# A change to a kernel

A Trainium2 kernel in raw Bass. Each change is traced through the code before it is run; then its result is given, and at the end why.

## The inputs

From the reference program:

~~~python
kernel_name = 'mk_pixart_seq_d1_seqx_r4_915f68'
~~~

The reference program's inputs, by name, type and shape:

~~~text
x: float32 [4, 512, 256]
cond_1024: float32 [4, 256]
ctx_768: float32 [4, 512, 192]
L0_xcond_ln1_w: float32 [256]
L0_xcond_ln1_b: float32 [256]
L0_xcond_g1_w: float32 [256, 256]
L0_xcond_g1_b: float32 [256]
L0_xcond_b1_w: float32 [256, 256]
L0_xcond_b1_b: float32 [256]
L0_xcond_ln2_w: float32 [256]
L0_xcond_ln2_b: float32 [256]
L0_xcond_g2_w: float32 [256, 256]
L0_xcond_g2_b: float32 [256]
L0_xcond_b2_w: float32 [256, 256]
L0_xcond_b2_b: float32 [256]
L0_xcond_sa_wq: float32 [256, 1024]
L0_xcond_sa_wkv: float32 [256, 2048]
L0_xcond_sa_wo: float32 [1024, 256]
L0_xcond_sa_bo: float32 [256]
L0_xcond_ca_lnc_w: float32 [192]
L0_xcond_ca_lnc_b: float32 [192]
L0_xcond_ca_wq: float32 [256, 1024]
L0_xcond_ca_wkv: float32 [192, 2048]
L0_xcond_ca_wo: float32 [1024, 256]
L0_xcond_ca_bo: float32 [256]
L0_xcond_ff_w1: float32 [256, 1024]
L0_xcond_ff_b1: float32 [1024]
L0_xcond_ff_w2: float32 [1024, 256]
L0_xcond_ff_b2: float32 [256]
~~~

## The kernel

This version passes the check below. Parts that the changes do not touch are left out, as marked.

~~~python
import concourse.bass as bass
from concourse import mybir
from contextlib import ExitStack
F32 = mybir.dt.float32
F32R = mybir.dt.float32r
ALU = mybir.AluOpType
ACT = mybir.ActivationFunctionType
AX = mybir.AxisListType
NB = 4
N = 512
TT = N // 128
D = 256
KT = D // 128
DC = 192
CK = DC // KT
DH = 64
H = 16
NP = H // 2
FF = 4 * D
FT = FF // 128
EPS = 1e-5
QKV = 3 * 128
WQKV = KT * QKV
WPACK = WQKV + D
PAIRS = 2 * NP * NB
QUADS = PAIRS // 2
FIRST = -4
JOBS = 2 * QUADS
SCALE = DH ** -0.5
LOADS = (5, 7)
def build(nc, x_d, ctx_d, pack_d, cond_d, ada_d, cols_d, ctxln_d, rows_d, w1_d, w2_d, rope_d, out_d):
    stack = ExitStack()
    with stack:
        attention_only = ExitStack()
        def sb(name, shape, dt=F32, where=stack):
            return where.enter_context(nc.sbuf_tensor(name, shape, dt))
        def sem(name):
            return stack.enter_context(nc.semaphore(name))
# ... lines 39 to 57 left out
        def asb(name, shape, dt=F32):
            return sb(name, shape, dt, attention_only)
# ... lines 60 to 84 left out
        w1_lo = sb("w1_lo", [128, KT, FF], F32R)
        w2_hi = sb("w2_hi", [128, FT, D], F32R)
        w2_lo = sb("w2_lo", [128, FT, D], F32R)
        w1_raw = sb("w1_raw", [128, KT, FF])
        w2_raw = sb("w2_raw", [128, FT, D])
        hid = sb("hid", [128, 4, N])
        hid_hi = sb("hid_hi", [128, 4, N], F32R)
        hid_lo = sb("hid_lo", [128, 4, N], F32R)
        ada_w = probs[:, 0:2, :, :].rearrange("p m k d -> p (m k d)")\
            .rearrange("p (m k d) -> p m k d", m=4, k=KT)
        rope_rows = acc[:, 0, 0, 0:2 * TT * 32].rearrange("p (s t f) -> p s t f", s=2, t=TT)
        y = z.rearrange("p t d -> p (t d)").rearrange("p (r n) -> p r n", r=2)
        raw_qk = lo.bitcast(F32)
        ps = stack.enter_context(nc.psum_tensor("ps", [128, 8, N], F32))
        def sum_ps(g):
            return ps[:, 6 if g == PAIRS - 1 else 0, :]
        av_ps = ps[:, 1, :]
        job_ps = (ps[:, 3, :], ps[:, 4, :])
        side_ps = (ps[:, 5, :], ps[:, 6, :])
        last_ps = (ps[:, 7, :], ps[:, 6, :])
        def ln_ps(n, r):
            return ps[:, (6 if n >= LAST - 1 else 2, 7)[r], :]
        def score_ps(i):
            return ps[:, 2 * (i % 2):2 * (i % 2) + 2, :]
        def peak_ps(i):
            return ps[:, 4 + 2 * (i % 2):6 + 2 * (i % 2), :]
        ada_in = sem("ada_in")
        ada2_in = sem("ada2_in")
# ... lines 113 to 136 left out
        rotated = sem("rotated")
# ... lines 138 to 144 left out
        v_kept = sem("v_kept")
# ... lines 146 to 160 left out
        ffw_loaded = sem("ffw_loaded")
        ffw2_loaded = sem("ffw2_loaded")
        ffw_high = sem("ffw_high")
        ffw_split = sem("ffw_split")
# ... lines 165 to 171 left out
        X, C = 0, 1
# ... lines 173 to 175 left out
        order += [(X, b, 1) for b in range(NB)]
        LAST = len(order) - 1
        def norm_of(kind, sublayer, b):
            return NB + b if kind == C else (b, 2 * NB + b, 3 * NB + b)[sublayer]
        norm_at = {n: (2 * n - 5, 2 * n - 5, 2 * n - 5, True) for n in range(1, NB)}
        for b in range(NB):
            norm_at[norm_of(C, 0, b)] = (5 + 4 * b, 6 + 4 * b, 7 + 4 * b, False)
            p = QUADS - 5 + 2 * b
            norm_at[norm_of(X, 1, b)] = (p, p, p, True)
        norm_at[norm_of(X, 2, 0)] = (PAIRS - 5, PAIRS - 4, PAIRS - 3, False)
        norm_at[norm_of(X, 2, 1)] = (PAIRS - 3, PAIRS - 2, PAIRS - 1, False)
        norm_at[norm_of(X, 2, 2)] = (PAIRS - 1, None, None, False)
        stats_in = {at[0]: n for n, at in norm_at.items()}
        rows_in_period = {at[1]: n for n, at in norm_at.items()}
        turned_in = {at[2]: n for n, at in norm_at.items()}
        low_in = {at[2] + 1: n for n, at in norm_at.items() if at[2]}
        bias_in = {at[0] + 3: n for n, at in norm_at.items() if at[1] is not None and order[n][0] == X}
        STATS = 2 * TT + 1
        STEPS = 6
        ADA_STEPS = 4 * KT
        split_in = {8 * w + dp: (w + 1, m) for w in range(NP - 1) for m, dp in enumerate((3, 4, 6, 9))}
        def source(n):
            kind, b, _ = order[n]
            return (x[:, b, :, :], 128) if kind == X else (ctx_in[:, :, :], CK)
        def quad(u):
            w, b = divmod(u, NB)
            return w, b, w // (NP // 2)
        def is_pair(g):
            return 0 <= g < PAIRS
        def is_quad(u):
            return 0 <= u < QUADS
        def is_job(j):
            return 0 <= j < JOBS
        def loads_until(w):
            return 16 * sum(LOADS[i // (NP // 2)] for i in range(w + 1))
        def refine_rstd(eng, n):
            eng.wait_ge(ln_guess, 2 * n + 2)
            eng.tensor_tensor(newton[:, :], rstd[:, :], rstd[:, :], ALU.mult).then_inc(ln_newton, 1)
            eng.wait_ge(ln_newton, STEPS * n + 1)
            eng.tensor_tensor(newton[:, :], newton[:, :], var_eps[:, :], ALU.mult).then_inc(ln_newton, 1)
            eng.wait_ge(ln_newton, STEPS * n + 2)
            eng.tensor_scalar(newton[:, :], newton[:, :], -0.5, 1.5, ALU.mult, ALU.add).then_inc(ln_newton, 1)
            eng.wait_ge(ln_newton, STEPS * n + 3)
            eng.tensor_tensor(rstd[:, :], newton[:, :], rstd[:, :], ALU.mult).then_inc(ln_newton, 1)
            eng.wait_ge(ln_newton, STEPS * n + 4)
            eng.tensor_tensor(newton[:, :], mean_var[:, :, 0], rstd[:, :], ALU.mult).then_inc(ln_newton, 1)
            eng.wait_ge(ln_newton, STEPS * n + 5)
            eng.tensor_scalar(centre[:, :], newton[:, :], -1.0, None, ALU.mult).then_inc(ln_newton, 1)
        def norm_split(eng, n, r):
            kind, b, _ = order[n]
            rows = source(n)[1]
            high, low = (xn_hi, xn_lo) if kind == X else (ctx_hi, ctx_lo)
            eng.wait_ge(ln_scaled, 2 * n + r + 1)
            eng.tensor_tensor(low[0:rows, b, r, :], y[0:rows, r, :], high[0:rows, b, r, :], ALU.subtract)\
               .then_inc(ln_split, 1)
        def low_weights(eng, w, m):
            eng.wait_ge(w_high, 4 * w + m + 1)
            if m < 2:
                for kt in range(KT):
                    c = slice(kt * D, (kt + 1) * D)
                    split = eng.tensor_tensor(w_lo[:, m, c].rearrange("p (e a f) -> p e a f", e=2, a=4),
                                              w_raw[:, m, c].rearrange("p (a e f) -> p e a f", e=2, a=4),
                                              w_hi[:, m, c].rearrange("p (e a f) -> p e a f", e=2, a=4),
                                              ALU.subtract)
                split.then_inc(w_split, 1)
            else:
                eng.tensor_tensor(w_lo[:, m, :], w_raw[:, m, :], w_hi[:, m, :], ALU.subtract)\
                   .then_inc(w_split, 1)
        block = stack.enter_context(nc.Block())
        @block.sync
        def _(sp):
# ... lines 247 to 266 left out
            def load_ctx(b):
                sp.dma_start(ctx_in[:, :, :], ctx_d[b].rearrange("(t p) d -> p t d", p=128)).then_inc(ctx_loaded, 16)
            def land(j):
                u, k = divmod(j, 2)
                sp.wait_ge(rotated, 2 * j + 1)
                for a in range(2):
                    g = 2 * u + a
                    if g >= 4:
                        sp.wait_ge(scored, 4 * (g - 4) + 4)
                    for e in range(2):
                        if a == 0 and e == 1:
                            sp.wait_ge(rotated, 2 * j + 2)
                        for h in range(2):
                            rows = DH * h + 32 * e
# ... lines 281 to 283 left out
            def land_max(g):
                sp.wait_ge(maxed, 4 * g + 4)
                if g == 0:
                    sp.wait_ge(const_ready, 6)
                else:
                    sp.wait_ge(scored, 4 * (g - 1) + 4)
                for h in range(2):
                    sp.dma_start(max_rows[DH * h:DH * h + 1, :].bitcast(F32), neg_max[:, g % 2, h, :])\
                      .then_inc(max_landed, 16)
            sp.dma_start(x[:, 0, :, :], x_d[0].rearrange("(t p) d -> p t d", p=128)).then_inc(x_in[0], 16)
            load_weights(0)
            for b in range(1, NB):
                sp.dma_start(x[:, b, :, :], x_d[b].rearrange("(t p) d -> p t d", p=128)).then_inc(x_in[b], 16)
            load_ctx(0)
            for p in range(FIRST, PAIRS):
                if is_pair(p + 1):
                    land_max(p + 1)
                if is_job(p + 4):
                    land(p + 4)
                if p % 8 == 1 and p // 8 < NP - 1:
                    w = p // 8
                    sp.wait_ge(w_split, 4 * w + 4)
                    load_weights(w + 1)
                n = rows_in_period.get(p)
                if n is not None and order[n][0] == C and order[n][1] + 1 < NB:
                    sp.wait_ge(ln_rows, TT * (n + 1))
                    load_ctx(order[n][1] + 1)
                if p == PAIRS - 6:
                    sp.wait_ge(w_split, 4 * NP)
                    sp.dma_start(w1_raw[:, :, :], w1_d).then_inc(ffw_loaded, 16)
            sp.wait_ge(rotated, 2 * JOBS)
            sp.dma_start(w2_raw[:, :, :], w2_d).then_inc(ffw2_loaded, 16)
            for b in range(NB):
                sp.wait_ge(y_added, b + 1)
                sp.dma_start(out_d[b].rearrange("(t p) d -> p t d", p=128), x[:, b, :, :]).then_inc(stored, 16)
            sp.wait_ge(stored, 16 * NB)
        @block.gpsimd
        def _(pool):
            pool.memset(ident[:, :], 0.0).then_inc(const_ready, 1)
            pool.memset(zero[:, :], 0.0).then_inc(const_ready, 1)
            pool.memset(pick[:, :].bitcast(F32), 1.0).then_inc(const_ready, 1)
# ... lines 325 to 342 left out
            def rotate(j):
                pool.wait_ge(roped, 2 * j + 2)
                if j > 0:
                    pool.wait_ge(landed, 128 * j)
                else:
                    pool.wait_ge(rope_turned, 1)
                pool.tensor_tensor(eo[:, 0, :], tmp[:, 0, 0, :], tmp[:, 1, 1, :], ALU.subtract).then_inc(rotated, 1)
                pool.tensor_tensor(eo[:, 1, :], tmp[:, 0, 1, :], tmp[:, 1, 0, :], ALU.add).then_inc(rotated, 1)
            def add_bias(n):
                b = order[n][1]
                sublayer = sum(1 for kind, _, _ in order[:n] if kind == X) // NB
                pool.wait_ge(ln_rows, TT * (n + 1))
                pool.tensor_tensor(x[:, b, :, :], x[:, b, :, :],
                                   bias_rows[:, sublayer, :].unsqueeze(1).broadcast_to([128, TT, D]),
                                   ALU.add).then_inc(biased, 1)
            def period(p):
                if p in low_in:
                    norm_split(pool, low_in[p], 0)
                    norm_split(pool, low_in[p], 1)
                if is_pair(p):
                    add_probs(p, 1)
                    add_probs(p, 2)
                n = stats_in.get(p)
                if n is not None and norm_at[n][3]:
                    refine_rstd(pool, n)
                if is_pair(p):
                    add_probs(p, 3)
                if n is not None and not norm_at[n][3]:
                    refine_rstd(pool, n)
                if p in split_in:
                    low_weights(pool, *split_in[p])
                if p in bias_in:
                    add_bias(bias_in[p])
                if is_job(p + 4):
                    rotate(p + 4)
            pool.wait_ge(rows_in, 16)
            add_bias(0)
            for p in range(FIRST, PAIRS):
                period(p)
            for n in (LAST - 2, LAST - 1, LAST):
                norm_split(pool, n, 0)
                norm_split(pool, n, 1)
                add_bias(n)
        @block.scalar
        def _(act):
            act.preload_act_table_set("natural_log_exp_and_others")
            act.dma_start(cond[:, :, :], cond_d).then_inc(ada_in, 16)
            act.dma_start(ada_w[:, 0:2, :, :], ada_d[:, 0:2]).then_inc(ada_in, 16)
            act.dma_start(cols[:, :], cols_d).then_inc(cols_in, 16)
# ... lines 392 to 396 left out
            def guess_rstd(n):
                act.wait_ge(ln_step, STATS * (n + 1))
                act.activation(rstd[:, :], var_eps[:, :], ACT.Ln).then_inc(ln_guess, 1)
                act.wait_ge(ln_guess, 2 * n + 1)
                act.activation(rstd[:, :], rstd[:, :], ACT.Exp, scale=-0.5).then_inc(ln_guess, 1)
            def norm_rows(n):
                src, rows = source(n)
                act.wait_ge(ln_newton, STEPS * (n + 1))
                if n > 0:
                    act.wait_ge(ln_split, 2 * n)
                for tt in range(TT):
                    act.activation(z[:, tt, 0:KT * rows], src[:, tt, :], ACT.Identity, bias=centre[:, tt:tt + 1],
                                   scale=rstd[:, tt:tt + 1]).then_inc(ln_rows, 1)
            def norm(n, r):
                kind, b, ada = order[n]
                rows = source(n)[1]
                act.wait_ge(ln_turned, 2 * n + 2)
                if kind == X:
                    scale, shift = ada_scale[:, ada, r, b:b + 1], ada_shift[:, ada, r, b:b + 1]
                else:
                    scale, shift = ctx_ln[:, 0, r:r + 1], ctx_ln[:, 1, r:r + 1]
                high = (xn_hi if kind == X else ctx_hi)[0:rows, b, r, :]
                turned_rows = ln_ps(n, r)[0:rows, :]
                act.activation(y[0:rows, r, :], turned_rows, ACT.Identity, bias=shift, scale=scale)
                act.activation(high, turned_rows, ACT.Identity, bias=shift, scale=scale).then_inc(ln_scaled, 1)
            def split_weights(w, m):
                act.wait_ge(w_loaded, loads_until(w))
                if w > 0:
                    last = NB * w - 1
                    if m == 0:
                        act.wait_ge(projected, 4 * last + 2)
                    elif m == 1:
                        act.wait_ge(projected, 4 * last + 4)
                    elif m == 2:
                        act.wait_ge(v_projected, 2 * last + 2)
                    else:
                        act.wait_ge(o_projected, 2 * last + 2)
                if m < 2:
                    for kt in range(KT):
                        c = slice(kt * D, (kt + 1) * D)
                        copied = act.copy(w_hi[:, m, c].rearrange("p (e a f) -> p e a f", e=2, a=4),
                                          w_raw[:, m, c].rearrange("p (a e f) -> p e a f", e=2, a=4))
                    copied.then_inc(w_high, 1)
                else:
                    act.copy(w_hi[:, m, :], w_raw[:, m, :]).then_inc(w_high, 1)
            def exp(g, i):
                act.wait_ge(scored, 4 * g + i + 1)
                if g > 0:
                    act.wait_ge(averaged, 4 * (g - 1) + i + 1)
                    act.wait_ge(added, 3 * (g - 1) + max(i, 1))
                act.activation(probs[:, i, :, :], score_ps(i), ACT.Exp, scale=SCALE).then_inc(exped, 1)
            def guess_inverse(g):
                act.wait_ge(summed, g + 1)
                if g > 0:
                    act.wait_ge(inverted, g)
                act.activation(inv[:, :], sum_ps(g), ACT.Ln).then_inc(logged, 1)
                act.wait_ge(logged, g + 1)
                act.activation(inv[:, :], inv[:, :], ACT.Exp, scale=-1.0).then_inc(guessed, 1)
            def high_qk(g):
                act.wait_ge(landed, 128 * (2 * (g // 2) + 2))
                if g >= 2:
                    act.wait_ge(scored, 4 * (g - 2) + 4)
                act.copy(hi[:, g % 2, :, :], raw_qk[:, g % 4, :, :]).then_inc(qk_high, 1)
            def keep_av(g):
                act.wait_ge(averaged, 4 * g + 4)
                if g > 0:
                    act.wait_ge(o_ready, g)
                act.copy(av[:, :], av_ps).then_inc(av_kept, 1)
            def high_o(g):
                act.wait_ge(o_ready, g + 1)
                if g >= 2:
                    act.wait_ge(o_projected, 2 * (g // 2))
                act.copy(o_hi[:, g % 2, :], sum_ps(g)).then_inc(o_high, 1)
            def keep_v(u, r):
                act.wait_ge(v_projected, 2 * u + r + 1)
                if u >= 2:
                    act.wait_ge(averaged, 4 * (2 * u - 3) + 4)
                act.copy(v[:, u % 2, 2 * r:2 * r + 2, :],
                         side_ps[r].rearrange("p (t d) -> p t d", t=2)).then_inc(v_kept, 1)
            def split_ffw(m, c):
                cut = slice(c * N, (c + 1) * N)
                if m == 0:
                    act.wait_ge(v_projected, 2 * QUADS)
                    act.wait_ge(ffw_loaded, 16)
                    high, raw = w1_hi.rearrange("p k f -> p (k f)"), w1_raw.rearrange("p k f -> p (k f)")
                else:
                    act.wait_ge(ffw2_loaded, 16)
                    high, raw = w2_hi.rearrange("p k f -> p (k f)"), w2_raw.rearrange("p k f -> p (k f)")
                act.copy(high[:, cut], raw[:, cut]).then_inc(ffw_high, 1)
            def period(p):
                u = p // 2
                if is_pair(p):
                    for i in range(TT):
                        exp(p, i)
                if is_pair(p - 1):
                    guess_inverse(p - 1)
                if is_pair(p + 2):
                    high_qk(p + 2)
                if p in split_in:
                    split_weights(*split_in[p])
                n = stats_in.get(p)
                at_once = n is not None and norm_at[n][3]
                if at_once:
                    guess_rstd(n)
                    norm_rows(n)
                if is_pair(p - 1):
                    high_o(p - 1)
                if is_pair(p):
                    keep_av(p)
                if n is not None and not at_once:
                    guess_rstd(n)
                turned = turned_in.get(p)
                turned_late = turned is not None and norm_at[turned][3]
                if turned is not None and not turned_late:
                    norm(turned, 0)
                    norm(turned, 1)
                if p % 2 == 1 and is_quad(u + 1):
                    keep_v(u + 1, 0)
                if turned_late:
                    norm(turned, 0)
                if p % 2 == 1 and is_quad(u + 1):
                    keep_v(u + 1, 1)
                if turned_late:
                    norm(turned, 1)
                n = rows_in_period.get(p)
                if n is not None and not norm_at[n][3]:
                    norm_rows(n)
                if p in (PAIRS - 2, PAIRS - 1):
                    for c in range(4):
                        split_ffw(p - PAIRS + 2, c)
            split_weights(0, 0)
            act.wait_ge(rope_in, 32)
            for s in range(2):
                act.copy(eo[:, s, :].rearrange("p (t h f) -> p t h f", t=TT, h=4),
                         rope_rows[:, s, :, :].unsqueeze(2).broadcast_to([128, TT, 4, 32])).then_inc(rope_wide, 1)
            act.wait_ge(rope_turned, 1)
            act.copy(rope[:, :, :], ps[:, 5:7, :]).then_inc(rope_kept, 1)
            split_weights(0, 1)
            guess_rstd(0)
            norm_rows(0)
            act.wait_ge(cols_in, 32)
            act.wait_ge(ada_step, ADA_STEPS)
            norm(0, 0)
            norm(0, 1)
            split_weights(0, 2)
            split_weights(0, 3)
            act.wait_ge(ada_step, 2 * ADA_STEPS)
            for p in range(FIRST, PAIRS):
                period(p)
            def gelu(b, f):
                act.wait_ge(hid_mm, 8 * b + f + 1)
                if f >= 4:
                    act.wait_ge(hid_split, 8 * b + f - 3)
                act.activation(hid[:, f % 4, :], ps[:, (f + 3) % 4, :], ACT.Gelu,
                               bias=cols[:, 8 * KT + f:8 * KT + f + 1]).then_inc(hid_ready, 1)
            norm_rows(LAST - 1)
            gelu(0, 0)
            gelu(0, 1)
            gelu(0, 2)
            act.preload_act_table_set("natural_log_exp_and_others")
            guess_inverse(PAIRS - 1)
            gelu(0, 3)
            high_o(PAIRS - 1)
            gelu(0, 4)
            gelu(0, 5)
            norm(LAST - 1, 0)
            norm(LAST - 1, 1)
            gelu(0, 6)
            gelu(0, 7)
            act.preload_act_table_set("natural_log_exp_and_others")
            guess_rstd(LAST)
            gelu(1, 0)
            norm_rows(LAST)
            for f in range(1, 5):
                gelu(1, f)
            norm(LAST, 0)
            norm(LAST, 1)
            for f in range(5, FT):
                gelu(1, f)
            for b in range(2, NB):
                for f in range(FT):
                    gelu(b, f)
        @block.tensor
        def _(pe):
            def modulate(a):
                pe.wait_ge(*((ada_in, 32), (ada2_in, 16))[a])
                for m in (2 * a, 2 * a + 1):
                    for kt in range(KT):
                        for kc in range(KT):
                            mm = pe.matmul(side_ps[a][:, (m * KT + kt) * NB:(m * KT + kt + 1) * NB],
                                           ada_w[:, m, kc, kt * 128:(kt + 1) * 128], cond[:, kc, :],
                                           start=(kc == 0), stop=(kc == KT - 1))
                mm.then_inc(ada_mm, 1)
            def turn_rope():
                pe.wait_ge(const_ready, 6)
                pe.wait_ge(rope_wide, 2)
                for s in range(2):
                    for tt in range(TT):
                        mm = pe.transpose(ps[:, 5 + s, tt * 128:(tt + 1) * 128],
                                          eo[:, s, tt * 128:(tt + 1) * 128], ident[:, :])
                mm.then_inc(rope_turned, 1)
            def parts(out, a_hi, a_lo, b_hi, b_lo, first=True, last=True):
                pe.matmul(out, a_hi, b_hi, start=first, stop=False)
                pe.matmul(out, a_hi, b_lo, start=False, stop=False)
                return pe.matmul(out, a_lo, b_hi, start=False, stop=last)
            def norm(n, r):
                rows = source(n)[1]
                if r == 0:
                    pe.wait_ge(ln_rows, TT * (n + 1))
                out = ln_ps(n, r)
                for tt in range(TT):
                    mm = pe.transpose(out[0:rows, tt * 128:(tt + 1) * 128],
                                      z[:, tt, r * rows:(r + 1) * rows], ident[:, :])
                mm.then_inc(ln_turned, 1)
            def project(j):
                u, k = divmod(j, 2)
                w, b, phase = quad(u)
                pe.wait_ge(w_split, 4 * w + k + 1)
                pe.wait_ge(ln_split, 2 * norm_of(X, phase, b) + 2)
                if k == 1 and phase == 1:
                    pe.wait_ge(ln_split, 2 * norm_of(C, 0, b) + 2)
                    rows, a_hi, a_lo = CK, ctx_hi, ctx_lo
                else:
                    rows, a_hi, a_lo = 128, xn_hi, xn_lo
                for e in range(2):
                    if 0 < j < 4:
                        pe.wait_ge(roped, 2 * (j - 1) + e + 1)
                    for kt in range(KT):
                        c = slice(kt * 256 + e * 128, kt * 256 + (e + 1) * 128)
                        mm = parts(job_ps[e], w_hi[0:rows, k, c], w_lo[0:rows, k, c],
                                   a_hi[0:rows, b, kt, :], a_lo[0:rows, b, kt, :], kt == 0, kt == KT - 1)
                    mm.then_inc(projected, 1)
            def project_v(u, r):
                w, b, phase = quad(u)
                if r == 0:
                    pe.wait_ge(w_split, 4 * w + 3)
                    if u == 0:
                        pe.wait_ge(ada_step, 2 * ADA_STEPS)
                rows, a_hi, a_lo = (CK, ctx_hi, ctx_lo) if phase == 1 else (128, xn_hi, xn_lo)
                for t in range(2):
                    cut = slice((2 * r + t) * 128, (2 * r + t + 1) * 128)
                    for kt in range(KT):
                        c = slice(kt * 256, (kt + 1) * 256)
                        mm = parts(side_ps[r][:, t * D:(t + 1) * D], a_hi[0:rows, b, kt, cut], a_lo[0:rows, b, kt, cut],
                                   w_hi[0:rows, 2, c], w_lo[0:rows, 2, c], kt == 0, kt == KT - 1)
                mm.then_inc(v_projected, 1)
            def project_out(u, r):
                w = quad(u)[0]
                if r == 0:
                    pe.wait_ge(o_low, 2 * u + 2)
                    pe.wait_ge(w_split, 4 * w + 4)
                out = last_ps[r] if u == QUADS - 1 else side_ps[r]
                for t in range(2):
                    cut = slice((2 * r + t) * 128, (2 * r + t + 1) * 128)
                    for a in range(2):
                        c = slice(a * D, (a + 1) * D)
                        mm = parts(out[:, t * D:(t + 1) * D], o_hi[:, a, cut], o_lo[:, a, cut],
                                   w_hi[:, 3, c], w_lo[:, 3, c], a == 0, a == 1)
                mm.then_inc(o_projected, 1)
            def side_free(p, r):
                u = p // 2
                if p % 2 == 0 and is_quad(u - 1):
                    pe.wait_ge(o_added, 2 * (u - 1) + r + 1)
                if p % 2 == 1 and is_quad(u + 1):
                    pe.wait_ge(v_kept, 2 * (u + 1) + r + 1)
            def score(g, kt):
                if kt == 0:
                    pe.wait_ge(qk_low, g + 1)
                    pe.wait_ge(max_landed, 32 * (g + 1))
                    if g > 0:
                        pe.wait_ge(av_kept, g)
                    if g > 1:
                        pe.wait_ge(o_low, g - 1)
                if kt == 1 and g - 1 in turned_in:
                    pe.wait_ge(ln_scaled, 2 * turned_in[g - 1] + 1)
                if kt >= 2:
                    pe.wait_ge(exped, 4 * g + kt - 1)
                cut = slice(kt * 128, (kt + 1) * 128)
                out = score_ps(kt)
                half = (slice(0, DH), slice(DH, 128))
                q_hi, k_hi = hi[:, g % 2, 0, :], hi[:, g % 2, 1, :]
                q_lo, k_lo = lo[:, g % 4, 0, :], lo[:, g % 4, 1, :]
                for h in range(2):
                    pe.matmul(out[:, h, :], pick[half[h], :], max_rows[half[h], :], start=True, stop=False)
                for h in range(2):
                    pe.matmul(out[:, h, :], k_hi[half[h], cut], q_hi[half[h], :], start=False, stop=False)
                for h in range(2):
                    pe.matmul(out[:, h, :], k_hi[half[h], cut], q_lo[half[h], :], start=False, stop=False)
                for h in range(2):
                    mm = pe.matmul(out[:, h, :], k_lo[half[h], cut], q_hi[half[h], :], start=False, stop=True)
                mm.then_inc(scored, 1)
            def peak(g, i):
                p = g - 1
# ... lines 690 to 701 left out
                for h in range(2):
                    half = slice(DH * h, DH * h + DH)
                    mm = pe.matmul(out[:, h, :], hi[half, g % 2, 0, cut], hi[half, g % 2, 1, :], start=True, stop=True)
                mm.then_inc(peaked, 1)
            def total(g):
                pe.wait_ge(added, 3 * g + 3)
                if is_pair(g + 1):
                    pe.wait_ge(exped, 4 * (g + 1) + 3)
                else:
                    pe.wait_ge(o_added, 2 * (QUADS - 1))
                for h in range(2):
                    mm = pe.matmul(sum_ps(g)[DH * h:DH * h + DH, :], ones[:, :], acc[:, g % 2, h, :], start=True, stop=True)
                mm.then_inc(summed, 1)
            def average(g, kt):
                u, a = divmod(g, 2)
                if kt == 0:
                    pe.wait_ge(v_kept, 2 * u + 2)
                    pe.wait_ge(exped, 4 * g + 3)
                elif kt == 3:
                    pe.wait_ge(exped, 4 * g + 4)
                for h in range(2):
                    c = a * 128 + h * DH
                    mm = pe.matmul(av_ps[DH * h:DH * h + DH, :], v[:, u % 2, kt, c:c + DH], probs[:, kt, h, :],
                                   start=(kt == 0), stop=(kt == TT - 1))
                mm.then_inc(averaged, 1)
            def period(p):
                u = p // 2
                for i in range(TT):
                    if is_pair(p):
                        score(p, i)
                    if is_pair(p + 1):
                        peak(p + 1, i)
                if is_pair(p - 1):
                    total(p - 1)
                if is_pair(p):
                    for kt in range(TT):
                        average(p, kt)
                if is_pair(p + 1):
                    pe.wait_ge(maxed, 4 * (p + 1) + 4)
                n = turned_in.get(p)
                at_once = n is not None and norm_at[n][3]
                if n is not None and not at_once:
                    norm(n, 0)
                    norm(n, 1)
                if is_job(p + 4):
                    project(p + 4)
                if p % 2 == 0 and is_quad(u - 1):
                    project_out(u - 1, 0)
                    project_out(u - 1, 1)
                if p % 2 == 1 and is_quad(u + 1):
                    project_v(u + 1, 0)
                if at_once:
                    norm(n, 0)
                    norm(n, 1)
                if p % 2 == 1 and is_quad(u + 1):
                    project_v(u + 1, 1)
            turn_rope()
            norm(0, 0)
            norm(0, 1)
            pe.wait_ge(rope_kept, 1)
            modulate(0)
            modulate(1)
            for p in range(FIRST, PAIRS):
                period(p)
            def mlp(b):
                pe.wait_ge(ln_split, 2 * (norm_of(X, 2, 0) + b) + 2)
                def hidden(f):
                    if f >= 4:
                        pe.wait_ge(hid_ready, 8 * b + f - 3)
                    if b == 0 and f == 1:
                        pe.wait_ge(o_low, PAIRS - 1)
                    if b == 0 and f == 2:
                        pe.wait_ge(av_kept, PAIRS)
                    if b == 0 and f == 3:
                        pe.wait_ge(ln_scaled, 2 * (LAST - 1))
                    cut = slice(f * 128, (f + 1) * 128)
                    for kt in range(KT):
                        mm = parts(ps[:, (f + 3) % 4, :], w1_hi[:, kt, cut], w1_lo[:, kt, cut],
                                   xn_hi[:, b, kt, :], xn_lo[:, b, kt, :], kt == 0, kt == KT - 1)
                    mm.then_inc(hid_mm, 1)
                def down(f):
                    if f == 0 and b > 0:
                        pe.wait_ge(y_added, b)
                    pe.wait_ge(hid_split, 8 * b + f + 1)
                    for tt in range(TT):
                        out = ps[:, 4 + tt // 2, tt % 2 * D:(tt % 2 + 1) * D]
                        cut = slice(tt * 128, (tt + 1) * 128)
                        high, low = hid_hi[:, f % 4, cut], hid_lo[:, f % 4, cut]
                        for n, (a, c) in enumerate(((high, w2_hi), (high, w2_lo), (low, w2_hi))):
                            mm = pe.matmul(out, a, c[:, f, :], start=(f == 0 and n == 0 and tt % 2 == 0),
                                           stop=(f == FT - 1 and n == 2), skip_group_check=True)
                    mm.then_inc(y_step, 1)
                def blocks(first, last):
                    for f in range(first, last):
                        if f + 3 < FT:
                            hidden(f + 3)
                        down(f)
                for f in range(3):
                    hidden(f)
                if b == 0:
                    total(PAIRS - 1)
                    pe.wait_ge(ffw_split, 8)
                    blocks(0, 3)
                    project_out(QUADS - 1, 0)
                    project_out(QUADS - 1, 1)
                    blocks(3, 5)
                    pe.wait_ge(o_added, 2 * QUADS)
                    norm(LAST - 1, 0)
                    norm(LAST - 1, 1)
                    blocks(5, FT)
                elif b == 1:
                    blocks(0, 4)
                    pe.wait_ge(ln_scaled, 2 * LAST)
                    norm(LAST, 0)
                    norm(LAST, 1)
                    blocks(4, FT)
                else:
                    blocks(0, FT)
            pe.wait_ge(ffw_split, 4)
            pe.wait_ge(o_added, 2 * (QUADS - 1))
            for b in range(NB):
                mlp(b)
        @block.vector
        def _(dve):
            def gamma(a, kt, beta=0):
                at = ((2 * a + beta) * KT + kt) * NB
                return side_ps[a][:, at:at + NB]
            def col(j, kt):
                return cols[:, j * KT + kt:j * KT + kt + 1]
            def modulate(a):
                dve.wait_ge(ada_mm, a + 1)
# ... lines 833 to 848 left out
            def norm_stats(n):
                kind, b, _ = order[n]
                src = source(n)[0]
                if kind == C:
                    dve.wait_ge(ctx_loaded, 16 * (b + 1))
                elif n < NB:
                    dve.wait_ge(x_in[b], 16)
                else:
                    sublayer = (n - NB) // NB
                    dve.wait_ge(o_added, 2 * (NB * (NP // 2 * sublayer - 1) + b) + 2)
                for tt in range(TT):
                    dve.bn_stats(stats[:, tt, :], src[:, tt, :]).then_inc(ln_step, 1)
                dve.wait_ge(ln_step, STATS * n + TT)
                if n > 0:
                    dve.wait_ge(ln_rows, TT * n)
                for tt in range(TT):
                    dve.bn_aggr(mean_var[:, tt, :], stats[:, tt, :]).then_inc(ln_step, 1)
                dve.wait_ge(ln_step, STATS * n + 2 * TT)
                dve.tensor_scalar(var_eps[:, :], mean_var[:, :, 1], EPS, None, ALU.add).then_inc(ln_step, 1)
            def peak(g, i):
                dve.wait_ge(peaked, 4 * g + i + 1)
                if i == 0 and g > 1:
                    dve.wait_ge(max_landed, 32 * (g - 1))
                dve.tensor_reduce(neg_max[:, g % 2, :, i], peak_ps(i), AX.X, ALU.max, negate=True).then_inc(maxed, 1)
            def normalise(g):
                dve.wait_ge(guessed, g + 1)
                o_ps = sum_ps(g)
                dve.scalar_tensor_tensor(o_ps, o_ps, -1.0, inv[:, :], ALU.mult, ALU.mult).then_inc(corrected, 1)
                dve.wait_ge(corrected, g + 1)
                dve.scalar_tensor_tensor(o_ps, o_ps, 2.0, inv[:, :], ALU.add, ALU.mult).then_inc(inverted, 1)
                dve.wait_ge(inverted, g + 1)
                dve.wait_ge(av_kept, g + 1)
                dve.tensor_tensor(o_ps, o_ps, av[:, :], ALU.mult).then_inc(o_ready, 1)
            def low_o(g):
                dve.wait_ge(o_high, g + 1)
                dve.tensor_tensor(o_lo[:, g % 2, :], sum_ps(g), o_hi[:, g % 2, :], ALU.subtract).then_inc(o_low, 1)
            def low_qk(g):
                dve.wait_ge(qk_high, g + 1)
                dve.tensor_tensor(lo[:, g % 4, :, :], raw_qk[:, g % 4, :, :], hi[:, g % 2, :, :], ALU.subtract)\
                   .then_inc(qk_low, 1)
            def rotate(j, e):
                dve.wait_ge(projected, 2 * j + e + 1)
                if j == 0:
                    dve.wait_ge(rope_kept, 1)
                elif e == 0:
                    dve.wait_ge(rotated, 2 * j)
                dve.tensor_tensor(tmp[:, e, :, :], job_ps[e].unsqueeze(1).broadcast_to([128, 2, N]), rope[:, :, :],
                                  ALU.mult).then_inc(roped, 1)
            def add_out(u, r):
                _, b, phase = quad(u)
                if r == 0:
                    dve.wait_ge(biased, NB * phase + b + 1)
                dve.wait_ge(o_projected, 2 * u + r + 1)
                rows = x[:, b, 2 * r:2 * r + 2, :]
                out = last_ps[r] if u == QUADS - 1 else side_ps[r]
                dve.tensor_tensor(rows, out.rearrange("p (t d) -> p t d", d=D), rows, ALU.add)\
                   .then_inc(o_added, 1)
            def split_ffw(m, c):
                cut = slice(c * N, (c + 1) * N)
                dve.wait_ge(ffw_high, 4 * m + c + 1)
                high, low, raw = ((w1_hi, w1_lo, w1_raw), (w2_hi, w2_lo, w2_raw))[m]
                flat = [t.rearrange("p k f -> p (k f)") for t in (high, low, raw)]
                dve.tensor_tensor(flat[1][:, cut], flat[2][:, cut], flat[0][:, cut], ALU.subtract)\
                   .then_inc(ffw_split, 1)
            def period(p):
                u = p // 2
                if is_pair(p + 1):
                    for i in range(TT):
                        peak(p + 1, i)
                n = stats_in.get(p)
                if n is not None:
                    norm_stats(n)
                if is_pair(p - 1):
                    normalise(p - 1)
                    low_o(p - 1)
                if n is None and is_pair(p + 2):
                    low_qk(p + 2)
                if is_job(p + 4):
                    rotate(p + 4, 0)
                    rotate(p + 4, 1)
                if n is not None and is_pair(p + 2):
                    low_qk(p + 2)
                if p % 2 == 0 and is_quad(u - 1):
                    add_out(u - 1, 0)
                    add_out(u - 1, 1)
                if p in (PAIRS - 2, PAIRS - 1):
                    for c in range(4):
                        split_ffw(p - PAIRS + 2, c)
            norm_stats(0)
            refine_rstd(dve, 0)
            low_weights(dve, 0, 0)
            low_weights(dve, 0, 1)
            modulate(0)
            norm_split(dve, 0, 0)
            norm_split(dve, 0, 1)
            modulate(1)
            low_weights(dve, 0, 2)
            low_weights(dve, 0, 3)
            for p in range(FIRST, PAIRS):
                period(p)
            def split_hid(b, f):
                dve.wait_ge(hid_ready, 8 * b + f + 1)
                if f >= 4:
                    dve.wait_ge(y_step, 8 * b + f - 3)
                dve.tensor_copy(hid_hi[:, f % 4, :], hid[:, f % 4, :]).then_inc(hid_rounded, 1)
                dve.wait_ge(hid_rounded, 8 * b + f + 1)
                dve.tensor_tensor(hid_lo[:, f % 4, :], hid[:, f % 4, :], hid_hi[:, f % 4, :], ALU.subtract)\
                   .then_inc(hid_split, 1)
            def add_y(b):
                dve.wait_ge(biased, 2 * NB + b + 1)
                dve.wait_ge(y_step, 8 * b + 8)
                rows = x[:, b, :, :].rearrange("p t d -> p (t d)")
                dve.tensor_tensor(rows, ps[:, 4:6, :].rearrange("p a n -> p (a n)"), rows, ALU.add)\
                   .then_inc(y_added, 1)
            for f in range(3):
                split_hid(0, f)
            normalise(PAIRS - 1)
            split_hid(0, 3)
            low_o(PAIRS - 1)
            split_hid(0, 4)
            add_out(QUADS - 1, 0)
            add_out(QUADS - 1, 1)
            split_hid(0, 5)
            norm_stats(LAST)
            split_hid(0, 6)
            split_hid(0, 7)
            add_y(0)
            refine_rstd(dve, LAST)
            for b in range(1, NB):
                for f in range(FT):
                    split_hid(b, f)
                add_y(b)
def rotation_table():
    import numpy as np
    inv = np.float32(1.0) / np.float32(10000.0) ** (np.arange(0, DH, 2, dtype=np.float32) / np.float32(DH))
    angle = np.arange(N, dtype=np.float32)[:, None] * inv[None, :]
    cos, sin = np.cos(angle), np.sin(angle)
    both = np.stack([np.concatenate([cos, cos], 1), np.concatenate([-sin, sin], 1)])
    both = both.reshape(2, TT, 128, 1, DH).transpose(2, 0, 1, 3, 4)
    factor = np.array([DH ** -0.5] * 2 + [1.0] * 2, np.float32).reshape(1, 1, 1, 4, 1)
    return np.ascontiguousarray(both * factor, np.float32)
def kernel(**inputs):
    import numpy as np
    import concourse.bacc as bacc
    from concourse.bass_utils import run_bass_kernel_spmd
    def get(name):
        return np.asarray(inputs[name if name in inputs else "L0_xcond_" + name])
    def by_rows(a, tiles):
        return a.reshape(tiles, -1, a.shape[-1]).transpose(1, 0, 2)
    def pairs(a, apart):
        a = a.reshape(-1, NP, 2, DH // 2, 2) if apart else a.reshape(-1, NP, 2, 2, DH // 2)
        if apart:
            a = a.transpose(0, 1, 2, 4, 3)
        return a.reshape(-1, NP, 128).transpose(1, 0, 2)
# ... lines 1003 to 1034 left out
    args = [nc.dram_tensor(n, a.shape, mybir.dt.from_np(a.dtype), kind="ExternalInput").ap()
            for n, a in arrays.items()]
    out = nc.dram_tensor("out", (NB, N, D), F32, kind="ExternalOutput").ap()
# ... lines 1038 to 1040 left out
~~~

## The check

Each version is built for the chip and then run in the instruction-level simulator with its race detector on. The run must end, and the outputs must be finite and agree with the reference within bounds. A version can fail by a data race, a semaphore race, a deadlock, NaN or inf, wrong values, a read of memory that it has not written, or a refusal by the build. The simulator fills memory that was never written with NaN and refuses most reads of bytes that still belong to an earlier tile.

## Change 1, to the kernel above

~~~diff
--- before.py
+++ after.py
@@ -96,6 +96,8 @@
         y = z.rearrange("p t d -> p (t d)").rearrange("p (r n) -> p r n", r=2)
         raw_qk = lo.bitcast(F32)
         ps = stack.enter_context(nc.psum_tensor("ps", [128, 8, N], F32))
+        def v_ps(u, r):
+            return ps[:, (3 if u == QUADS - 1 else 5) + r, :]
         def sum_ps(g):
             return ps[:, 6 if g == PAIRS - 1 else 0, :]
         av_ps = ps[:, 1, :]
@@ -182,14 +184,18 @@
             norm_at[norm_of(C, 0, b)] = (5 + 4 * b, 6 + 4 * b, 7 + 4 * b, False)
             p = QUADS - 5 + 2 * b
             norm_at[norm_of(X, 1, b)] = (p, p, p, True)
-        norm_at[norm_of(X, 2, 0)] = (PAIRS - 5, PAIRS - 4, PAIRS - 3, False)
-        norm_at[norm_of(X, 2, 1)] = (PAIRS - 3, PAIRS - 2, PAIRS - 1, False)
+        norm_at[norm_of(X, 2, 0)] = (PAIRS - 5, PAIRS - 5, PAIRS - 4, True)
+        norm_at[norm_of(X, 2, 1)] = (PAIRS - 3, PAIRS - 3, PAIRS - 2, True)
         norm_at[norm_of(X, 2, 2)] = (PAIRS - 1, None, None, False)
         stats_in = {at[0]: n for n, at in norm_at.items()}
         rows_in_period = {at[1]: n for n, at in norm_at.items()}
         turned_in = {at[2]: n for n, at in norm_at.items()}
         low_in = {at[2] + 1: n for n, at in norm_at.items() if at[2]}
         bias_in = {at[0] + 3: n for n, at in norm_at.items() if at[1] is not None and order[n][0] == X}
+        bias_in.pop(PAIRS - 2)
+        bias_in[PAIRS - 1] = norm_of(X, 2, 0)
+        v_in = {2 * u - 1: u for u in range(QUADS - 1)}
+        v_in[PAIRS - 4] = QUADS - 1
         STATS = 2 * TT + 1
         STEPS = 6
         ADA_STEPS = 4 * KT
@@ -311,8 +317,9 @@
                 if p == PAIRS - 6:
                     sp.wait_ge(w_split, 4 * NP)
                     sp.dma_start(w1_raw[:, :, :], w1_d).then_inc(ffw_loaded, 16)
-            sp.wait_ge(rotated, 2 * JOBS)
-            sp.dma_start(w2_raw[:, :, :], w2_d).then_inc(ffw2_loaded, 16)
+                if p == PAIRS - 4:
+                    sp.wait_ge(rotated, 2 * JOBS)
+                    sp.dma_start(w2_raw[:, :, :], w2_d).then_inc(ffw2_loaded, 16)
             for b in range(NB):
                 sp.wait_ge(y_added, b + 1)
                 sp.dma_start(out_d[b].rearrange("(t p) d -> p t d", p=128), x[:, b, :, :]).then_inc(stored, 16)
@@ -379,7 +386,8 @@
             add_bias(0)
             for p in range(FIRST, PAIRS):
                 period(p)
-            for n in (LAST - 2, LAST - 1, LAST):
+            add_bias(LAST - 2)
+            for n in (LAST - 1, LAST):
                 norm_split(pool, n, 0)
                 norm_split(pool, n, 1)
                 add_bias(n)
@@ -472,7 +480,7 @@
                 if u >= 2:
                     act.wait_ge(averaged, 4 * (2 * u - 3) + 4)
                 act.copy(v[:, u % 2, 2 * r:2 * r + 2, :],
-                         side_ps[r].rearrange("p (t d) -> p t d", t=2)).then_inc(v_kept, 1)
+                         v_ps(u, r).rearrange("p (t d) -> p t d", t=2)).then_inc(v_kept, 1)
             def split_ffw(m, c):
                 cut = slice(c * N, (c + 1) * N)
                 if m == 0:
@@ -506,24 +514,24 @@
                 if n is not None and not at_once:
                     guess_rstd(n)
                 turned = turned_in.get(p)
-                turned_late = turned is not None and norm_at[turned][3]
+                turned_late = turned is not None and norm_at[turned][0] == p
                 if turned is not None and not turned_late:
                     norm(turned, 0)
                     norm(turned, 1)
-                if p % 2 == 1 and is_quad(u + 1):
-                    keep_v(u + 1, 0)
+                if p in v_in:
+                    keep_v(v_in[p], 0)
                 if turned_late:
                     norm(turned, 0)
-                if p % 2 == 1 and is_quad(u + 1):
-                    keep_v(u + 1, 1)
+                if p in v_in:
+                    keep_v(v_in[p], 1)
                 if turned_late:
                     norm(turned, 1)
                 n = rows_in_period.get(p)
                 if n is not None and not norm_at[n][3]:
                     norm_rows(n)
-                if p in (PAIRS - 2, PAIRS - 1):
+                if p in (PAIRS - 3, PAIRS - 2):
                     for c in range(4):
-                        split_ffw(p - PAIRS + 2, c)
+                        split_ffw(p - PAIRS + 3, c)
             split_weights(0, 0)
             act.wait_ge(rope_in, 32)
             for s in range(2):
@@ -549,30 +557,26 @@
                     act.wait_ge(hid_split, 8 * b + f - 3)
                 act.activation(hid[:, f % 4, :], ps[:, (f + 3) % 4, :], ACT.Gelu,
                                bias=cols[:, 8 * KT + f:8 * KT + f + 1]).then_inc(hid_ready, 1)
-            norm_rows(LAST - 1)
+            guess_inverse(PAIRS - 1)
             gelu(0, 0)
+            high_o(PAIRS - 1)
             gelu(0, 1)
             gelu(0, 2)
-            act.preload_act_table_set("natural_log_exp_and_others")
-            guess_inverse(PAIRS - 1)
-            gelu(0, 3)
-            high_o(PAIRS - 1)
-            gelu(0, 4)
-            gelu(0, 5)
+            norm_rows(LAST - 1)
+            for f in range(3, 7):
+                gelu(0, f)
             norm(LAST - 1, 0)
             norm(LAST - 1, 1)
-            gelu(0, 6)
             gelu(0, 7)
             act.preload_act_table_set("natural_log_exp_and_others")
             guess_rstd(LAST)
             gelu(1, 0)
             norm_rows(LAST)
-            for f in range(1, 5):
+            for f in range(1, 7):
                 gelu(1, f)
             norm(LAST, 0)
             norm(LAST, 1)
-            for f in range(5, FT):
-                gelu(1, f)
+            gelu(1, 7)
             for b in range(2, NB):
                 for f in range(FT):
                     gelu(b, f)
@@ -637,7 +641,7 @@
                     cut = slice((2 * r + t) * 128, (2 * r + t + 1) * 128)
                     for kt in range(KT):
                         c = slice(kt * 256, (kt + 1) * 256)
-                        mm = parts(side_ps[r][:, t * D:(t + 1) * D], a_hi[0:rows, b, kt, cut], a_lo[0:rows, b, kt, cut],
+                        mm = parts(v_ps(u, r)[:, t * D:(t + 1) * D], a_hi[0:rows, b, kt, cut], a_lo[0:rows, b, kt, cut],
                                    w_hi[0:rows, 2, c], w_lo[0:rows, 2, c], kt == 0, kt == KT - 1)
                 mm.then_inc(v_projected, 1)
             def project_out(u, r):
@@ -657,8 +661,8 @@
                 u = p // 2
                 if p % 2 == 0 and is_quad(u - 1):
                     pe.wait_ge(o_added, 2 * (u - 1) + r + 1)
-                if p % 2 == 1 and is_quad(u + 1):
-                    pe.wait_ge(v_kept, 2 * (u + 1) + r + 1)
+                if p in v_in:
+                    pe.wait_ge(v_kept, 2 * v_in[p] + (2 if v_in[p] == QUADS - 1 else r + 1))
             def score(g, kt):
                 if kt == 0:
                     pe.wait_ge(qk_low, g + 1)
@@ -739,22 +743,22 @@
                 if is_pair(p + 1):
                     pe.wait_ge(maxed, 4 * (p + 1) + 4)
                 n = turned_in.get(p)
-                at_once = n is not None and norm_at[n][3]
+                at_once = n is not None and norm_at[n][0] == p
                 if n is not None and not at_once:
                     norm(n, 0)
                     norm(n, 1)
                 if is_job(p + 4):
                     project(p + 4)
+                if p in v_in:
+                    project_v(v_in[p], 0)
+                if at_once:
+                    norm(n, 0)
+                    norm(n, 1)
+                if p in v_in:
+                    project_v(v_in[p], 1)
                 if p % 2 == 0 and is_quad(u - 1):
                     project_out(u - 1, 0)
                     project_out(u - 1, 1)
-                if p % 2 == 1 and is_quad(u + 1):
-                    project_v(u + 1, 0)
-                if at_once:
-                    norm(n, 0)
-                    norm(n, 1)
-                if p % 2 == 1 and is_quad(u + 1):
-                    project_v(u + 1, 1)
             turn_rope()
             norm(0, 0)
             norm(0, 1)
@@ -796,19 +800,21 @@
                         if f + 3 < FT:
                             hidden(f + 3)
                         down(f)
-                for f in range(3):
-                    hidden(f)
+                hidden(0)
                 if b == 0:
                     total(PAIRS - 1)
+                hidden(1)
+                hidden(2)
+                if b == 0:
                     pe.wait_ge(ffw_split, 8)
-                    blocks(0, 3)
+                    blocks(0, 1)
                     project_out(QUADS - 1, 0)
                     project_out(QUADS - 1, 1)
-                    blocks(3, 5)
+                    blocks(1, 4)
                     pe.wait_ge(o_added, 2 * QUADS)
                     norm(LAST - 1, 0)
                     norm(LAST - 1, 1)
-                    blocks(5, FT)
+                    blocks(4, FT)
                 elif b == 1:
                     blocks(0, 4)
                     pe.wait_ge(ln_scaled, 2 * LAST)
@@ -931,9 +937,9 @@
                 if p % 2 == 0 and is_quad(u - 1):
                     add_out(u - 1, 0)
                     add_out(u - 1, 1)
-                if p in (PAIRS - 2, PAIRS - 1):
+                if p in (PAIRS - 3, PAIRS - 2):
                     for c in range(4):
-                        split_ffw(p - PAIRS + 2, c)
+                        split_ffw(p - PAIRS + 3, c)
             norm_stats(0)
             refine_rstd(dve, 0)
             low_weights(dve, 0, 0)
@@ -960,18 +966,17 @@
                 rows = x[:, b, :, :].rearrange("p t d -> p (t d)")
                 dve.tensor_tensor(rows, ps[:, 4:6, :].rearrange("p a n -> p (a n)"), rows, ALU.add)\
                    .then_inc(y_added, 1)
-            for f in range(3):
-                split_hid(0, f)
             normalise(PAIRS - 1)
-            split_hid(0, 3)
+            split_hid(0, 0)
             low_o(PAIRS - 1)
-            split_hid(0, 4)
+            split_hid(0, 1)
+            split_hid(0, 2)
             add_out(QUADS - 1, 0)
             add_out(QUADS - 1, 1)
-            split_hid(0, 5)
+            split_hid(0, 3)
             norm_stats(LAST)
-            split_hid(0, 6)
-            split_hid(0, 7)
+            for f in range(4, FT):
+                split_hid(0, f)
             add_y(0)
             refine_rstd(dve, LAST)
             for b in range(1, NB):
~~~

### Trace

**Step 1. Hunks in order.** With the constants, PAIRS=64, QUADS=32, JOBS=64 and LAST=15. Norms 12 to 15 are the last sublayer.
- New `v_ps(u, r)`: banks 5, 6, except u=31, which uses banks 3, 4.
- `norm_at`: norm 12 becomes (59,59,60,True), norm 13 becomes (61,61,62,True).
- `bias_in`: key 62 popped, key 63 set to 12. `v_in`: -1→0 up to 59→30, and 60→31.
- SP: the w2_raw load moves into period 60.
- Pool tail: only `add_bias(13)`; norm 13's split leaves the tail.
- `keep_v` and `project_v` use `v_ps`. `turned_late`/`at_once` test `norm_at[..][0] == p`.
- `split_ffw` on Act and DVE moves to periods 61, 62.
- The Act, PE and DVE tails are reordered and one table preload is dropped.
- `side_free` waits on v_kept through `v_in`. `project_out` goes after `project_v`.

**Step 2. Do the dictionaries agree across engines?**
- `stats_in`: 59→12, 61→13, 63→14. `turned_in`: 60→12, 62→13. `low_in`: 61→12, 63→13.
- `bias_in` held 62→12 and 64→13, so `pop(62)` finds its key. Key 64 never runs, and norm 13's bias is the tail's `add_bias(LAST - 2)`.
- Pool order of `biased` remains 12, 13, 14, 15, giving 9 to 12, as `add_y` expects from `2 * NB + b + 1`.
- Norms of the form (p,p,p,True) still satisfy `[0] == p`. The context norms (5,6,7) do not, so both keep their old branch.
- Norms 12 and 13 take the early branch for turning on both PE and Act.

**Step 3. Norm 12 and 13 dataflow.** Can z be overwritten while in use?
- Act period 59: `guess_rstd(12)` waits ln_step 117 from DVE period 59, where `norm_stats(12)` needs o_added 58, given by `add_out(28)` in period 58.
- Pool period 59 refines before `add_probs(p, 3)`. Act has issued all four exps by then, so no cycle forms.
- `norm_rows(12)` waits ln_split 24, then writes z. PE period 60 waits ln_rows 52 and transposes into banks 2, 7.
- Act period 60 writes y (the same bytes as z) after ln_turned 26. Pool splits at the start of 61.
- `norm_rows(13)` in 61 waits ln_split 26, which pool gives before its own refine. Norm 14's rows wait ln_split 28, from pool period 63.
- The chain is closed by `act.wait_ge(ln_split, 2 * n)`.

xn_hi for b=0 is rewritten in period 60. Its last readers in attention are jobs up to 56, issued in period 52. For b=1 the last is job 58, in 54. PE matmuls complete in order and Act waits on a later transpose.

**Step 4. Banks 3 and 4 for quad 31.** Are they free in period 60?
- `project(p + 4)` ends at p=59, so no job writes `job_ps` in 60.
- Bank 3 carries score(60,3); `average(60, 3)` waits `exped` 244, after exp has read it.
- Bank 4 carries peak(61); PE waits `maxed` 248 before the projections.
- So project_v(31) writes free banks. The two groups in each bank run one after the other, which suits the Trainium skill's rule on `first_mm` clearing a whole bank.

Who frees them? Period 61 issues score(61,0) on banks 0, 1, then peak(62,0) on 4, 5, then score(61,1) on 2, 3. `side_free(60, r)` now waits v_kept 62+2=64, both halves at once. Its call lies in the omitted lines of `peak`; the waits for r=0 belong to the peak that reuses bank 5, which precedes score(61,1). The left-out call is not guessed at further.

**Step 5. v slot.** `keep_v(31, r)` writes slot 1, last used by pairs 58, 59. It waits averaged 4·59+4=240, which PE meets in period 59. `average(62, 0)` waits v_kept 64. Closed.

**Step 6. FFN loads one period earlier.** Could w1_hi, w2_hi or w2_raw overwrite live attention memory?
- `split_ffw(0)` still waits v_projected 64, now met in period 60, and ffw_loaded. w2_hi follows in Act order, after ffw2_loaded.
- w2_raw still waits `rotated` 128, which covers pool's last reads of tmp.
- The old place also followed `land_max(63)`, so it came after the last landing DMAs. If w2_raw shared bytes with eo, job 63's landings could still be reading. The allocation lines are omitted. The printed guard names only `rotated`, which fits tmp (8 KiB, w2_raw's size). This remains a residual doubt.

DVE period 61 waits on the end of Act 61, and 62 on the end of Act 62. PE 62 needs maxed for pair 63 from the start of DVE 62, which needs Act 61 and, through PE's scores, the first exps of Act 62. There is no cycle.

**Step 7. Tail, block 0.** Act begins with `guess_inverse(63)`, needing summed 64.
- PE: hidden(0) on bank 3, then total(63) on bank 6. DVE normalises, Act runs gelu(0,0), then high_o(63).
- hidden(1) on bank 0 waits o_low 63. hidden(2) on bank 1 waits av_kept 64. hidden(3) on bank 2 waits ln_scaled 28, so norm 13's reads of banks 2, 7 are done before project_out(31) takes bank 7.
- down(0) needs hid_split 1; DVE gives it right after `normalise`. Banks 4, 5 are free by o_added 62 and v_kept.
- project_out(31) waits o_low 64, so bank 6 is no longer read. `add_out(31)` gives o_added 64 before split_hid(0,3).
- blocks(1,4) ends with down(3), needing hid_split 4; Act's gelu(0,3) follows norm_rows(14), whose ln_newton 90 and ln_split 28 come from pool period 63.
- PE then waits o_added 64 and turns norm 14 into banks 6, 7.
- Act runs gelu(0,6), whose hidden(6) was issued within blocks(1,4), before that turn. norm(14) follows, and gelu(0,7) uses hidden(7), issued after it.

Every wait is met by an earlier instruction.

**Step 8. Block 1.** DVE refines norm 15 after add_y(0), with ln_guess 32 from Act after gelu(0,7). norm_rows(15) follows gelu(1,0). PE issues hidden up to 6 in blocks(0,4), then transposes. Act's gelu(1,1..6) needs just those, then norm(15), then gelu(1,7) with hidden(7). No cycle.

**Step 9. Activation tables.** `guess_inverse(63)` now runs before any Gelu, with the log/exp set still active from the attention exps, so the dropped preload is not missed. The preload before `guess_rstd(LAST)` stays.

**Step 10. Weighing.** No printed line yields a race, a cycle or a stale read. The riskiest new access is v for quad 31 in banks 3 and 4, closed by `pe.wait_ge(v_kept, 2 * v_in[p] + (2 if v_in[p] == QUADS - 1 else r + 1))`. The early w2_raw load leaves a small chance of a race in unseen allocation. The forecast is a pass.

Verdict before the run: it passes the check (chance of passing: 83 in 100).

### Result

The version passed the check. It also gave the right result on a Trainium2 chip.

## Why change 1 passed

A near version deadlocked:

~~~text
DeadlockException: Deadlock detected!
simulate(): machine quiescent with 6 timeline(s) still parked — deadlock:
  Core 0: PE waits for ACT, ACT waits for PE.
  Core 0: PE is stuck at I-5069 (EventSemaphore, just before kernel.py:728): v_kept (Sem137) is 0 and must be >= 2. ACT I-2444 (TensorCopy, kernel.py:482) would add 1, but comes 23 instructions after I-2404, where ACT is stuck; 61 more instructions would add to it.
  Core 0: ACT is stuck at I-2404 (TensorCopy, kernel.py:472): averaged (Sem141) is 0 and must be >= 4. PE I-5071 (Matmult, kernel.py:728) would add 1, but comes 2 instructions after I-5069, where PE is stuck; 255 more instructions would add to it.
[cut]
~~~

From that version to this one:

~~~diff
--- before.py
+++ after.py
@@ -195,5 +195,5 @@
         bias_in.pop(PAIRS - 2)
         bias_in[PAIRS - 1] = norm_of(X, 2, 0)
-        v_in = {2 * u - 1: u for u in range(1, QUADS - 1)}
+        v_in = {2 * u - 1: u for u in range(QUADS - 1)}
         v_in[PAIRS - 4] = QUADS - 1
         STATS = 2 * TT + 1
@@ -663,5 +663,5 @@
                     pe.wait_ge(o_added, 2 * (u - 1) + r + 1)
                 if p in v_in:
-                    pe.wait_ge(v_kept, 2 * v_in[p] + r + 1)
+                    pe.wait_ge(v_kept, 2 * v_in[p] + (2 if v_in[p] == QUADS - 1 else r + 1))
             def score(g, kt):
                 if kt == 0:
~~~

The near version breaks at the first quad. The old test `p % 2 == 1 and is_quad(u + 1)` is true at p=-1, where u=-1 and the quad is 0. The new lookup must hold that key, and `v_in = {2 * u - 1: u for u in range(QUADS - 1)}` gives -1→0. So in period -1 PE issues `project_v(0, ...)` and Act issues both halves of `keep_v(0, ...)`. These lift v_kept to 2 before `average(0, 0)` waits for 2.

The near version starts the range at 1, so quad 0 is neither projected nor kept. The message shows PE with v_kept 0, needing 2, and Act with averaged 0, needing 4. These fit `average(0, 0)` and `keep_av(0)`. The next increment of v_kept is Act I-2444. By program order it is `keep_v(1, 0)`, the first half of quad 1, in period 1, behind `keep_av(0)`. One increment plus "61 more" makes 62, which is 31 quads of two halves: exactly one quad is missing.

The deciding rule comes from the code and the message: each engine takes its waits in program order, and the increment stood behind a wait on the other engine.

The trace in hindsight. Steps 7 and 8 decided the forecast by walking the tail's waits, and steps 4 and 5 by following quad 31 through banks 3 and 4 and its slot of `v`. The near version's deadlock lies at the other end. Step 1 lists "`v_in`: -1→0", the right value, but no step runs that first trip against `average(0, 0)`, so the key was listed and its use was not traced.

Step 4 rests partly on the left-out lines of `peak`, where `side_free` is called. Step 6 leaves open "residual doubt" about where w2_raw lies, since the allocation is not printed. The pass settles both for the simulator; on the chip, the right result was reported.

To carry over. When a condition on the loop index is replaced by a lookup table shared by several engines, list the keys the old condition accepted, negative prologue periods included. Check that the first consumer's semaphore count is still reached.
